# A change to a kernel

A Trainium2 kernel in raw Bass. Each change is traced through the code before it is run; then its result is given, and at the end why.

## The inputs

From the reference program:

~~~python
kernel_name = 'mk_adj_resnorm_d1_adj_r2_b901a1'
_drawn_inputs = setup_inputs
def setup_inputs(seed: int=0):
    np.random.seed(seed)
    _w = jnp.asarray
    def _rec_inputs():
        import jax
        import jax.numpy as jnp
        _gk = jax.random.key(seed)
        x = -1.394e-06 + 0.9999 * jax.random.normal(jax.random.fold_in(_gk, 1), (4096, 256), jnp.float32)
        _a = jax.random.bernoulli(jax.random.fold_in(_gk, 2), 0.000488281, (4096, 4096))
        _a = jnp.logical_or(_a, jnp.eye(4096, dtype=bool))
        adj = _a
        return (x, adj)
    x, adj = _rec_inputs()
    def _L0_gnn_setup():
        import jax, jax.numpy as jnp
        import numpy as np
        import math
        N = 4096
        D_IN = 256
        LOCAL_D = 256
        GLOBAL_D = 256
        key = jax.random.key(seed)
        ks = jax.random.split(key, 16)
        s = 1.0 / math.sqrt(D_IN)
        adj = jax.random.bernoulli(ks[0], 0.01, (N, N))
        adj = adj | jnp.eye(N, dtype=bool)
        return {'adj_matrix': adj, 'x': jax.random.normal(ks[1], (N, D_IN), jnp.float32), 'masked_x': jax.random.normal(ks[2], (N, D_IN), jnp.float32), 'Wlq': jax.random.normal(ks[3], (D_IN, LOCAL_D), jnp.float32) * s, 'Wlk': jax.random.normal(ks[4], (D_IN, LOCAL_D), jnp.float32) * s, 'Wlv': jax.random.normal(ks[5], (D_IN, D_IN), jnp.float32) * s, 'blv': jax.random.normal(ks[6], (D_IN,), jnp.float32) * 0.01, 'Wgq': jax.random.normal(ks[7], (D_IN, GLOBAL_D), jnp.float32) * s, 'Wgk': jax.random.normal(ks[8], (D_IN, GLOBAL_D), jnp.float32) * s, 'Wgv': jax.random.normal(ks[9], (D_IN, D_IN), jnp.float32) * s, 'bgv': jax.random.normal(ks[10], (D_IN,), jnp.float32) * 0.01, 'Wes': jax.random.normal(ks[11], (D_IN, 1), jnp.float32) * s, 'Wev': jax.random.normal(ks[12], (D_IN, D_IN), jnp.float32) * s, 'bev': jax.random.normal(ks[13], (D_IN,), jnp.float32) * 0.01}
    _L0_gnn_all = _L0_gnn_setup()
    _L0_gnn_in = {k: v for k, v in _L0_gnn_all.items() if k in ('masked_x', 'Wlq', 'Wlk', 'Wlv', 'blv', 'Wgq', 'Wgk', 'Wgv', 'bgv', 'Wes', 'Wev', 'bev')}
    del _L0_gnn_all
    return {'x': x, 'adj': adj, 'L0_gnn_masked_x': _L0_gnn_in['masked_x'], 'L0_gnn_Wlq': _L0_gnn_in['Wlq'], 'L0_gnn_Wlk': _L0_gnn_in['Wlk'], 'L0_gnn_Wlv': _L0_gnn_in['Wlv'], 'L0_gnn_blv': _L0_gnn_in['blv'], 'L0_gnn_Wgq': _L0_gnn_in['Wgq'], 'L0_gnn_Wgk': _L0_gnn_in['Wgk'], 'L0_gnn_Wgv': _L0_gnn_in['Wgv'], 'L0_gnn_bgv': _L0_gnn_in['bgv'], 'L0_gnn_Wes': _L0_gnn_in['Wes'], 'L0_gnn_Wev': _L0_gnn_in['Wev'], 'L0_gnn_bev': _L0_gnn_in['bev']}
def setup_inputs(seed=0):
    import zlib
    import numpy as np
    out = dict(_drawn_inputs(seed))
    spreads = {}
    factors = {'L0_gnn_blv': 8.0,
     'L0_gnn_Wgq': 8.0,
     'L0_gnn_Wgk': 8.0,
     'L0_gnn_Wgv': 24.336,
     'L0_gnn_bgv': 33.996,
     'L0_gnn_bev': 33.413}
    for name, (base, spread) in spreads.items():
        noise = np.random.default_rng([zlib.crc32(name.encode()), seed]).standard_normal(out[name].shape)
        drawn = base * np.exp(spread * noise) if base else spread * noise
        out[name] = jnp.asarray(drawn.astype(out[name].dtype))
    for name, factor in factors.items():
        out[name] = (out[name] * factor).astype(out[name].dtype)
    return out
~~~

## The kernel

This version passes the check below. Parts that the changes do not touch are left out, as marked.

~~~python
import numpy as np
import concourse.bass as bass
from concourse import mybir
from contextlib import ExitStack
F32 = mybir.dt.float32
F16 = mybir.dt.float16
I32 = mybir.dt.int32
U32 = mybir.dt.uint32
U16 = mybir.dt.uint16
U8 = mybir.dt.uint8
ALU = mybir.AluOpType
ACT = mybir.ActivationFunctionType
AX = mybir.AxisListType
N = 4096
D = 256
P = 128
H = D // P
TILES = N // P
GROUP = 512
GROUPS = N // GROUP
CHUNKS = GROUP // P
MASKED = -1000000000.0
UNLISTED = -1.0e30
SURE = 9.0e8
SCALE = 1.0 / 16.0
EPS = 1e-05
G = 8
NG = TILES // G
PAIRS = TILES // 2
WORDS = 256
SLOTS = 16
LEVELS = 2
LISTED = GROUP - P
LC = LISTED // P
CENTRE = 2048.0
EXPONENT = 0x7F800000
STEPS_OF_GROUP = 53
AHEAD = 4
EARLY = 6
ROWS = 8
def build(nc, x, adj, masked_x, Wlq, Wlk, Wlv, blv, Wgq, Wgk, Wgv, bgv, Wes, Wev, bev, out):
    ctx = ExitStack()
    with ctx:
        def sb(name, shape, dt=F32):
            return ctx.enter_context(nc.sbuf_tensor(name, shape, dt))
        def sem(name):
            return ctx.enter_context(nc.semaphore(name))
# ... lines 48 to 51 left out
        x_all = sb("x_all", [P, TILES, D])
# ... lines 53 to 58 left out
        w = {k: sb(k, [P, H, D]) for k in ("wlq", "wlk", "wlv", "wgq", "wgk", "wgv")}
        xT = [sb(f"xT{i}", [P, H, GROUP]) for i in range(2)]
        wT = {k: halves(v) for k, v in (("wlq", xT[0][:, 0, :]), ("wlk", xT[0][:, 1, :]), ("wgq", xT[1][:, 0, :]))}
        A = sb("A", [P, H, D])
        wevx = sb("wevx", [P, H, D + 2])
        blv_b = sb("blv_b", [P, D])
        bev_b = sb("bev_b", [P, D])
        bgv_b = sb("bgv_b", [P, D])
        gV_b = sb("gV_b", [P, D])
        three = sb("three", [3, D])
        ident = sb("ident", [P, P])
        verdict = sb("verdict", [P, 4])
        general_i = sb("general_i", [P, 1], I32)
        before = sb("before", [P, P])
        ones = sb("ones", [P, P])
        mean_col = sb("mean_col", [P, 1])
        eps_col = sb("eps_col", [P, 1])
        power = sb("power", [P, 1])
        word_row = sb("word_row", [P, WORDS])
# ... lines 78 to 105 left out
        R = sb("R", [P, G, SLOTS + 2], F16)
# ... lines 107 to 120 left out
        E_early = [x_all[:, 2 * i:2 * i + 2, :].rearrange("p t d -> p (t d)")[:, 0:D + 2] for i in range(EARLY - 3)]
        mT = sb("mT", [P, H, P])
        TT = [sb(f"TT{i}", [P, H * P]) for i in range(2)]
        idx_t = [sb(f"idx_t{i}", [P, LC], U32) for i in range(AHEAD)]
        E = [sb(f"E{i}", [P, D + 2]) for i in range(AHEAD)]
        em = [sb(f"em{i}", [P, 1]) for i in range(2)]
        bias = [sb(f"bias{i}", [P, GROUP]) for i in range(2)]
        S = [sb(f"S{i}", [P, GROUP]) for i in range(2)]
        PT = [sb(f"PT{i}", [P, CHUNKS, P]) for i in range(2)]
        stT = [sb(f"stT{i}", [3, P]) for i in range(2)]
        OT = [sb(f"OT{i}", [P, H, P]) for i in range(2)]
        mT_early = [halves(S[i // 2][:, i % 2 * D:(i % 2 + 1) * D]) if i < 4 else PT[0][:, (i - 4) * H:(i - 3) * H, :] for i in range(EARLY)]
        mx = [sb(f"mx{i}", [P, 1]) for i in range(2)]
        negm = [sb(f"negm{i}", [P, 1]) for i in range(AHEAD)]
        st = [sb(f"st{i}", [P, 8]) for i in range(AHEAD)]
        acc = [sb(f"acc{i}", [P, D]) for i in range(2)]
        acc2 = [sb(f"acc2{i}", [P, D]) for i in range(2)]
        y = [sb(f"y{i}", [P, D]) for i in range(2)]
        o_t = [sb(f"o_t{i}", [P, D]) for i in range(2)]
        stats = [sb(f"stats{i}", [P, 6]) for i in range(2)]
        mv = [sb(f"mv{i}", [P, 2]) for i in range(2)]
        ve = [sb(f"ve{i}", [P, 1]) for i in range(2)]
        rstd = [sb(f"rstd{i}", [P, 1]) for i in range(2)]
        bank = [ctx.enter_context(nc.psum_tensor(f"bank{i}", [P, 512], F32)) for i in range(8)]
        S_ = {}
        def s(name):
            if name not in S_:
                S_[name] = sem("s_" + name)
            return S_[name]
        for n in ("w w1 x const gconst own zeroed or1 or2 or3 code top decode counts offs R masks G idx "
                  "wT wTc prod prodc xsum passed_v passed_p mTp mT TTp TT Ep E em stp stT "
                  "idxc bias xTp xT Sp Sm negm exp PTp PT OTp OT Wp ep acc y st pw norm verdict verdictp").split():
            s(n)
        nW = 10 * 16
        def loaded(name, t, buf, of, dmas=1):
            return 16 * dmas // of * (t - buf) + 16 * dmas
        for i in range(2):
            s(f"out{i}")
        for i in range(4):
            s(f"adj{i}")
            s(f"x{i}")
        for i in range(AHEAD):
            s(f"gath{i}")
        for i in range(ROWS):
            s(f"rows{i}")
        LEAD = 4
        LAG = 2
        def TT_of(t, k):
            return TT_early[t] if isinstance(t, int) and t < EARLY - 1 else TT[k % 2]
        def E_of(t, k):
            return E_early[t] if isinstance(t, int) and t < EARLY - 3 else E[k % AHEAD]
        def values_of(t):
            if isinstance(t, int) and t < EARLY - 2:
                return {-2: [3], -1: [4, 5]}.get(t, [])
            return [t + 2] if tile(t + 2) else []
        def early(t):
            return isinstance(t, int) and t < EARLY
        def tile(t):
            return not isinstance(t, int) or 0 <= t < TILES
        def listed(g):
            return not isinstance(g, int) or g < NG
        def some_wait(n):
            return not isinstance(n, int) or n > 0
        def schedule(eng, step):
            for j in range(G):
                step(0, j - LEAD, j, (j + G - LEAD) % G)
            with eng.Fori(1, NG - 1) as g:
                for j in range(G):
                    step(g, G * g + (j - LEAD), j, (j + G - LEAD) % G)
            for j in range(G + LEAD + LAG):
                step(NG - 1, G * (NG - 1) - LEAD + j, j, (j + G - LEAD) % G)
# ... lines 192 to 194 left out
        def _(sp):
            def load_pair(p, buf):
                sp.dma_start((adj_p + adj_first)[buf][:, :, :], adj[bass.ts(p, 2 * P), :].rearrange("(j p) n -> p j n", p=P)).then_inc(s(f"adj{buf}"), 16)
            def rows_in(t, r):
                sp.dma_start(m_row[r], masked_x[bass.ts(t, P), :]).then_inc(s(f"rows{r}"), 16)
                sp.dma_start(x_own[r], x[bass.ts(t, P), :]).then_inc(s(f"rows{r}"), 16)
# ... lines 201 to 206 left out
                rows_in(t, t)
            load_pair(3, 3)
            for q in range(4):
                ts = slice(q * TILES // 4, (q + 1) * TILES // 4)
                sp.dma_start(x_all[:, ts, :], rows(x)[:, ts, :]).then_inc(s(f"x{q}"), 16)
            for name, a in (("wlv", Wlv), ("wgk", Wgk), ("wgv", Wgv)):
                sp.dma_start(w[name][:, :, :], half(a)).then_inc(s("w"), 16)
            sp.dma_start(wevx[:, :, 0:D], half(Wev)).then_inc(s("w"), 16)
            sp.dma_start(wevx[:, :, D + 1:D + 2], half(Wes), allow_slow_non_contiguous=True).then_inc(s("w"), 16)
            for i, a in ((1, bev), (2, blv)):
                sp.dma_start(three[i:i + 1, :], a.rearrange("(a n) -> a n", a=1)).then_inc(s("w"), 16)
            for b, a in ((blv_b, blv), (bev_b, bev), (bgv_b, bgv)):
                sp.dma_start(b[:, 0:D], a.rearrange("(a n) -> a n", a=1).broadcast_to([P, D])).then_inc(s("w"), 16)
            def step(g, t, j, k):
                if tile(t + 5) and not early(t + 5):
                    if some_wait(t - 2):
                        sp.wait_ge(s("norm"), t - 2)
                    rows_in(t + 5, (k + 5) % ROWS)
                first = (g + 1) * (G // 2)
                if listed(g + 1) and j == 0:
                    sp.wait_ge(s("or1"), first)
                    load_pair(first, 0)
                    load_pair(first + 1, 1)
                elif listed(g + 1) and j < G // 2 - 1:
                    sp.wait_ge(s("or1"), first + j)
                    load_pair(first + j + 1, (j + 1) % 2)
                if tile(t - 2):
                    sp.wait_ge(s("norm"), t - 1)
                    sp.dma_start(out[bass.ts(t - 2, P), :], o_t[k % 2][:, :]).then_inc(s(f"out{k % 2}"), 16)
# ... lines 236 to 239 left out
        def _(pool):
            g_ = nc.gpsimd
            g_.memset(ident[:, :], 0.0).then_inc(s("gconst"), 1)
            g_.memset(ones[:, :], 1.0).then_inc(s("gconst"), 1)
            g_.memset(zero_blk[:, :], 0).then_inc(s("gconst"), 1)
            g_.iota(word_row[:, :], [[1, WORDS]], base=0, channel_multiplier=0, allow_small_or_imprecise_dtypes=True).then_inc(s("gconst"), 1)
            pool.wait_ge(s("gconst"), 4)
            def own_block(p, j, buf):
                t = 2 * p + j
                a = (adj_p + adj_first)[buf]
                blk = a[:, j, bass.ts(t, P)]
                g_.tensor_copy(one(mask_own[:, bass.ts(t, 1), :]), blk).then_inc(s("own"), 1)
                pool.wait_ge(s("own"), t + 1)
                pool.sem_inc(s("passed_p"), 1)
                g_.tensor_copy(a[:, j, :].bitcast(U32)[:, bass.ts(t, P // 4)], zero_blk[:, :]).then_inc(s("zeroed"), 1)
            def own_blocks(p, buf, first=False):
                pool.wait_ge(s(f"adj{buf}"), 16 if first else loaded("adj", p - 2, buf, 2))
                pool.sem_inc(s("passed_p"), 1)
                for j in range(2):
                    own_block(p, j, buf)
# ... lines 260 to 262 left out
            g_.affine_select(out=before[:, :], in_=ones[:, :], compare_op=ALU.is_gt, fill=0.0,
                             base=0, pattern=[[1, P]], channel_multiplier=-1).then_inc(s("const"), 1)
            g_.memset(mean_col[:, :], 1.0 / N).then_inc(s("const"), 1)
            g_.memset(eps_col[:, :], EPS).then_inc(s("const"), 1)
            g_.memset(power[:, :], -0.5).then_inc(s("const"), 1)
            g_.iota(place_row[:, :], [[1, LISTED]], base=0, channel_multiplier=0, allow_small_or_imprecise_dtypes=True).then_inc(s("const"), 1)
            g_.iota(place_col[:, :, :], [[0, G], [P, LC], [0, 2]], base=0, channel_multiplier=1, allow_small_or_imprecise_dtypes=True).then_inc(s("const"), 1)
            g_.iota(slot_row[:, :], [[1, SLOTS // 2]], base=0, channel_multiplier=0, allow_small_or_imprecise_dtypes=True).then_inc(s("const"), 1)
            for p in range(1, G // 2):
                own_blocks(p, p, first=True)
            for i in range(2):
                pool.wait_ge(s(f"x{2 * i}"), 16)
                pool.wait_ge(s(f"x{2 * i + 1}"), 16)
                g_.tensor_tensor(x_all[:, 16 * i:16 * i + 8, :], x_all[:, 16 * i:16 * i + 8, :], x_all[:, 16 * i + 8:16 * i + 16, :], ALU.add).then_inc(s("xsum"), 1)
            def step(g, t, j, k):
                if tile(t + 3):
                    r = (k + 3) % AHEAD
                    if j:
                        pool.wait_ge(s("idx"), g + 1)
                    if some_wait(t):
                        pool.wait_ge(s("OTp"), t)
                    pool.sem_inc(s("passed_p"), 1)
                    g_.tensor_copy(idx_t[r][:, :], one(idx_all[:, bass.ts(t + 3, 1), :])).then_inc(s("idxc"), 1)
                    pool.wait_ge(s("idxc"), t + 4)
                    pool.sem_inc(s("passed_p"), 1)
                    for c in range(LC):
                        g_.indirect_dma_start(out=x_list[r][:, c, :], out_offset=None, in_=x,
                                              in_offset=bass.IndirectOffsetOnAxis(ap=idx_t[r][:, c:c + 1], axis=0),
                                              bounds_check=N - 1).then_inc(s(f"gath{r}"), 16)
                if tile(t - 1):
                    b = (k + 1) % 2
                    pool.wait_ge(s("st"), 2 * t)
                    g_.tensor_tensor(ve[b][:, :], mv[b][:, 1:2], eps_col[:, :], ALU.add).then_inc(s("pw"), 1)
                    pool.wait_ge(s("pw"), 2 * t - 1)
                    g_.tensor_tensor(rstd[b][:, :], ve[b][:, :], power[:, :], ALU.pow).then_inc(s("pw"), 1)
                if listed(g + 1) and j < G // 2:
                    own_blocks((g + 1) * (G // 2) + j, j % 2)
            schedule(pool, step)
        @block.scalar
        def _(act):
            a_ = nc.scalar
            for i, k in enumerate(("wlq", "wlk", "wgq")):
                act.wait_ge(s("wT"), i + 1)
                a_.copy(wT[k][:, :, :], halves(bank[5 + i][:, :])).then_inc(s("wTc"), 1)
            act.wait_ge(s("prod"), 1)
            a_.mul(A[:, :, :], halves(bank[3][:, :]), SCALE).then_inc(s("prodc"), 1)
            for t in range(EARLY):
                act.wait_ge(s("mTp"), t + 1)
                a_.copy(mT_early[t], halves(bank[6][:, 0:H * P])).then_inc(s("mT"), 1)
                act.wait_ge(s("TTp"), t + 1)
                a_.copy(TT_of(t, t)[:, :], bank[6][:, 0:H * P]).then_inc(s("TT"), 1)
            act.wait_ge(s("prod"), 2)
            for h in range(H):
                a_.copy(xbarB[:, h, :], bank[1 + h][:, 0:1].broadcast_to([P, P])).then_inc(s("prodc"), 1)
            act.wait_ge(s("prod"), 3)
            a_.copy(gKT[:, :], bank[3][:, 0:H]).then_inc(s("prodc"), 1)
            act.wait_ge(s("prod"), 4)
            a_.copy(three[0:1, :], bank[0][0:1, 0:D]).then_inc(s("prodc"), 1)
            a_.copy(gV_b[:, :], bank[0][:, 0:D]).then_inc(s("prodc"), 1)
            act.wait_ge(s("prod"), 5)
            act.wait_ge(s("w"), nW)
            a_.mul(wevx[:, :, D], bank[4][:, 0:H], SCALE).then_inc(s("prodc"), 1)
            for t in range(EARLY - 3):
                act.wait_ge(s("Ep"), t + 1)
                a_.copy(E_of(t, t)[:, :], bank[6][:, 0:D + 2]).then_inc(s("E"), 1)
            def step(g, t, j, k):
                if tile(t):
                    act.wait_ge(s("PTp"), t + 1)
                    a_.copy(PT[k % 2][:, :, :], bank[3][:, :].rearrange("p (c q) -> p c q", c=CHUNKS)).then_inc(s("PT"), 1)
                if tile(t + 2):
                    b = k % 2
                    if some_wait(t + 1):
                        act.wait_ge(s("Sm"), t + 1)
                    else:
                        act.wait_ge(s("masks"), 1)
                    a_.activation(bias[b][:, 0:P], one(mask_own[:, bass.ts(t + 2, 1), :]), ACT.Copy, scale=-UNLISTED, bias=UNLISTED).then_inc(s("bias"), 1)
                    a_.activation(bias[b][:, P:GROUP], one(mask_list[:, bass.ts(t + 2, 1), :]), ACT.Copy, scale=-UNLISTED, bias=UNLISTED).then_inc(s("bias"), 1)
                if tile(t + 2) and not early(t + 2):
                    act.wait_ge(s("mTp"), t + 3)
                    a_.copy(mT[:, :, :], halves(bank[6][:, 0:H * P])).then_inc(s("mT"), 1)
                if tile(t):
                    act.wait_ge(s("stp"), t + 1)
                    a_.copy(stT[k % 2][:, :], bank[4][0:3, 2 * P:3 * P]).then_inc(s("stT"), 1)
                if tile(t + 1):
                    r = (k + 1) % AHEAD
                    b = (k + 1) % 2
                    act.wait_ge(s("negm"), t + 2)
                    a_.activation(S[b][:, :], S[b][:, :], ACT.Exp, bias=negm[r][:, 0:1], accum_out=st[r][:, 2:3]).then_inc(s("exp"), 1)
                    a_.activation(st[r][:, 0:2], E_of(t + 1, k + 1)[:, D:D + 2], ACT.Exp, bias=negm[r][:, 0:1]).then_inc(s("exp"), 1)
                if tile(t + 2):
                    b = k % 2
                    for h in range(H):
                        act.wait_ge(s("xTp"), 2 * (t + 2) + h + 1)
                        a_.copy(xT[b][:, h, :], bank[h][:, :]).then_inc(s("xT"), 1)
                if tile(t + 2) and not early(t + 2):
                    b = k % 2
                    act.wait_ge(s("TTp"), t + 3)
                    a_.copy(TT[b][:, :], bank[6][:, 0:H * P]).then_inc(s("TT"), 1)
                if tile(t):
                    b = k % 2
                    act.wait_ge(s("OTp"), t + 1)
                    a_.copy(OT[b][:, :, :], halves(bank[4][:, 0:H * P])).then_inc(s("OT"), 1)
                for v in values_of(t):
                    act.wait_ge(s("Ep"), v + 1)
                    if not early(v):
                        act.wait_ge(s("acc"), v - 3)
                    a_.copy(E[v % AHEAD if isinstance(v, int) else (k + 2) % AHEAD][:, :], bank[6][:, 0:D + 2]).then_inc(s("E"), 1)
            schedule(act, step)
        @block.vector
        def _(dve):
            v_ = nc.vector
            def pack(g, i):
                if True:
# ... lines 376 to 387 left out
                    v_.scalar_tensor_tensor(code[:, :, :], or3[:, :, :].bitcast(U16), 256.0,
                                            word_row[:, :].unsqueeze(1).broadcast_to([P, 2, WORDS]),
                                            ALU.mult, ALU.add).then_inc(s("code"), 1)
                    dve.wait_ge(s("code"), p + 1)
                    dve.sem_inc(s("passed_v"), 1)
# ... lines 393 to 396 left out
            def decode(g):
# ... lines 398 to 403 left out
                dve.wait_ge(s("decode"), base + 2)
                v_.tensor_scalar(bits[:, 0, :], word_i[:, :], 2.0, None, ALU.mult).then_inc(s("decode"), 1)
                for l in range(LEVELS):
                    dve.wait_ge(s("decode"), base + 4 + 2 * l)
# ... lines 408 to 425 left out
                dve.sem_inc(s("passed_v"), 1)
# ... lines 427 to 440 left out
            def masks(g):
# ... lines 442 to 445 left out
                v_.tensor_copy(R[:, :, SLOTS], bank[7][:, 0:G]).then_inc(s("decode"), 1)
                v_.tensor_tensor(R[:, :, SLOTS + 1], bank[7][:, 0:G], n2[:, :, 0], ALU.add).then_inc(s("R"), 1)
                v_.tensor_scalar(mxt[:, :], bank[7][:, G:2 * G], -float(LISTED), None, ALU.add).then_inc(s("decode"), 1)
                k += 9
                dve.wait_ge(s("decode"), base + k)
# ... lines 451 to 458 left out
            def select(g):
# ... lines 460 to 469 left out
                dve.wait_ge(s("decode"), base + k)
                v_.tensor_tensor(hitk[:, :, :], hit[:, :, :], gk[:, :, 0:SLOTS], ALU.mult).then_inc(s("decode"), 1)
                k += 1
                dve.wait_ge(s("decode"), base + k)
                v_.reduce_sum(keyf[:, :], hitk[:, :, :], axis=AX.X).then_inc(s("decode"), 1)
                k += 1
                dve.wait_ge(s("decode"), base + k)
                v_.tensor_scalar(keyg[:, :], keyf[:, :], CENTRE - 1.0, 0.0, ALU.add, ALU.max).then_inc(s("decode"), 1)
                k += 1
                dve.wait_ge(s("decode"), base + k)
# ... lines 480 to 486 left out
            select(0)
            def scores(t, b, r, Et):
                dve.wait_ge(s("E"), t + 1)
                v_.tensor_tensor(em[b][:, :], Et[:, D:D + 1], Et[:, D + 1:D + 2], ALU.max).then_inc(s("em"), 1)
                dve.wait_ge(s("bias"), 2 * t + 2)
                dve.wait_ge(s("Sp"), t + 1)
                if some_wait(t - 1):
                    dve.wait_ge(s("PTp"), t - 1)
                dve.sem_inc(s("passed_v"), 1)
                v_.tensor_tensor_reduce(out=S[b][:, :], in0=bank[2][:, :], in1=bias[b][:, :], scale=1.0, scalar=-3.0e38,
                                        op0=ALU.add, op1=ALU.max, accum_out=mx[b][:, 0:1]).then_inc(s("Sm"), 1)
                dve.wait_ge(s("Sm"), t + 1)
                dve.wait_ge(s("em"), t + 1)
                v_.tensor_scalar(negm[r][:, :], mx[b][:, :], em[b][:, :], -1.0, ALU.max, ALU.mult).then_inc(s("negm"), 1)
            def epilogue(t, j, Et):
                b, r, q = j % 2, j % AHEAD, j % ROWS
                dve.wait_ge(s("exp"), 2 * t + 2)
                v_.reduce_sum(st[r][:, 3:4], st[r][:, 0:3], axis=AX.X).then_inc(s("ep"), 1)
                v_.tensor_copy(one(negm_all[:, bass.ts(t, 1), :]), negm[r][:, :]).then_inc(s("ep"), 1)
                dve.wait_ge(s("ep"), 3 * t + 1)
                v_.reciprocal(st[r][:, 4:5], st[r][:, 3:4]).then_inc(s("ep"), 1)
                dve.wait_ge(s("Wp"), t + 1)
                v_.scalar_tensor_tensor(acc[b][:, :], Et[:, 0:D], st[r][:, 1:2], bank[5][:, 0:D], ALU.mult, ALU.add).then_inc(s("acc"), 1)
                dve.wait_ge(s("acc"), t + 1)
                dve.wait_ge(s("ep"), 3 * t + 3)
                dve.wait_ge(s(f"rows{q}"), loaded("rows", t, q, ROWS, 2))
                v_.scalar_tensor_tensor(acc2[b][:, :], acc[b][:, :], st[r][:, 4:5], m_row[q], ALU.mult, ALU.max).then_inc(s("y"), 1)
                dve.wait_ge(s("y"), 2 * t + 1)
                v_.tensor_tensor(y[b][:, :], acc2[b][:, :], x_own[q], ALU.add).then_inc(s("y"), 1)
                if tile(t - 1):
                    normalise(t - 1, (j + 1) % 2)
                dve.wait_ge(s("y"), 2 * t + 2)
                dve.sem_inc(s("passed_v"), 1)
                v_.bn_stats(stats[b][:, :], y[b][:, :]).then_inc(s("st"), 1)
                dve.wait_ge(s("st"), 2 * t + 1)
                dve.sem_inc(s("passed_v"), 1)
                v_.bn_aggr(mv[b][:, :], stats[b][:, :]).then_inc(s("st"), 1)
            def normalise(t, b):
                dve.wait_ge(s("pw"), 2 * t + 2)
                if some_wait(t - 1):
                    dve.wait_ge(s(f"out{b}"), 8 * (t - b))
                v_.tensor_scalar(o_t[b][:, :], y[b][:, :], mv[b][:, 0:1], rstd[b][:, :], ALU.subtract, ALU.mult).then_inc(s("norm"), 1)
            def step(g, t, j, k):
                if tile(t + 1):
                    scores(t + 1, (k + 1) % 2, (k + 1) % AHEAD, E_of(t + 1, k + 1))
                if tile(t - 1):
                    epilogue(t - 1, (k + 7) % ROWS, E_of(t - 1, k + 3))
                elif isinstance(t, int) and t == TILES + 1:
                    normalise(TILES - 1, (TILES - 1) % 2)
                if j == 0 and some_wait(g):
                    select(g)
                if listed(g + 1):
                    if 1 <= j <= G // 2:
                        pack(g + 1, j - 1)
                    elif j == G - 3:
                        decode(g + 1)
                    elif j == G - 2:
                        compact(g + 1)
                    elif j == G - 1:
                        masks(g + 1)
# ... lines 547 to 550 left out
            dve.wait_ge(s("verdict"), 2)
            v_.tensor_scalar(verdict[:, 2:3], verdict[:, 1:2], -SURE, verdict[:, 0:1], ALU.add, ALU.max).then_inc(s("verdict"), 1)
            dve.wait_ge(s("verdict"), 3)
            v_.tensor_scalar(verdict[:, 3:4], verdict[:, 2:3], 0.0, None, ALU.is_gt).then_inc(s("verdict"), 1)
# ... lines 555 to 557 left out
        def _(pe):
# ... lines 559 to 561 left out
            for i, k in enumerate(("wlq", "wlk", "wgq")):
                for d in range(H):
                    for c in range(H):
                        last = t_.transpose(bank[5 + i][:, c * D + d * P:c * D + (d + 1) * P],
                                            w[k][:, d, c * P:(c + 1) * P], ident[:, :])
                last.then_inc(s("wT"), 1)
            pe.wait_ge(s("wTc"), 2)
            for d in range(H):
                for c in range(H):
                    last = t_.matmul(bank[3][:, d * D:(d + 1) * D], wT["wlq"][:, c, d * P:(d + 1) * P],
                                     wT["wlk"][:, c, :], start=(c == 0), stop=(c == H - 1))
            last.then_inc(s("prod"), 1)
            pe.wait_ge(s("prodc"), 1)
            def starts(g):
                pe.wait_ge(s("counts"), g + 1)
                t_.matmul(bank[7][:, 0:G], before[:, :], n_row[:, :], start=True, stop=True)
                t_.matmul(bank[7][:, G:2 * G], ones[:, :], n_row[:, :], start=True, stop=True).then_inc(s("offs"), 1)
            def slots(g):
                pe.wait_ge(s("R"), g + 1)
                pe.wait_ge(s("masks"), g + 1)
                for t in range(G):
                    for c in range(LC):
                        o = (t * LC + c) * 20
                        last = t_.matmul(bank[7][:, o:o + SLOTS + 2],
                                         one(mask_list[:, bass.ts(g * G + t, 1), c * P:(c + 1) * P]),
                                         R[:, t, :], start=True, stop=True)
                last.then_inc(s("G"), 1)
            def masked_transposed(t, q):
                pe.wait_ge(s(f"rows{q}"), loaded("rows", t, q, ROWS, 2))
                if some_wait(t):
                    pe.wait_ge(s("TT" if early(t) else "E"), t)
                for h in range(H):
                    ins = t_.transpose(bank[6][:, h * P:(h + 1) * P], m_row[q][:, h * P:(h + 1) * P], ident[:, :])
                ins.then_inc(s("mTp"), 1)
            def masked_keys(t, mT=mT):
                pe.wait_ge(s("mT"), t + 1)
                for o in range(H):
                    for h in range(H):
                        ins = t_.matmul(bank[6][:, o * P:(o + 1) * P], A[:, h, o * P:(o + 1) * P], mT[:, h, :],
                                        start=(h == 0), stop=(h == H - 1))
                ins.then_inc(s("TTp"), 1)
            def masked_values(t, mT=mT):
                if early(t) and t:
                    pe.wait_ge(s("E"), t)
                else:
                    pe.wait_ge(s("TT"), EARLY if early(t) else t + 1)
                for h in range(H):
                    ins = t_.matmul(bank[6][:, 0:D + 2], mT[:, h, :], wevx[:, h, :], start=(h == 0), stop=(h == H - 1))
                ins.then_inc(s("Ep"), 1)
            for t in range(EARLY):
                masked_transposed(t, t)
                masked_keys(t, mT_early[t])
            for i in range(2):
                pe.wait_ge(s("xsum"), i + 1)
                for t in range(8):
                    for h in range(H):
                        last = t_.matmul(bank[1 + h][:, 0:1], x_all[:, 16 * i + t, h * P:(h + 1) * P], mean_col[:, :],
                                         start=(i + t == 0), stop=(i + t == 8))
                if i == 0:
                    starts(0)
            last.then_inc(s("prod"), 1)
            slots(0)
            pe.wait_ge(s("w"), nW)
            pe.wait_ge(s("prodc"), 3)
            for c in range(H):
                for h in range(H):
                    last = t_.matmul(bank[3][:, c:c + 1], w["wgk"][:, h, c * P:(c + 1) * P], xbarB[:, h, 0:1],
                                     start=(h == 0), stop=(h == H - 1))
            last.then_inc(s("prod"), 1)
            for h in range(H):
                t_.matmul(bank[0][:, 0:D], xbarB[:, h, :], w["wgv"][:, h, :], start=(h == 0), stop=False)
            t_.matmul(bank[0][:, 0:D], ones[0:1, :], bgv_b[0:1, :], start=False, stop=True).then_inc(s("prod"), 1)
            pe.wait_ge(s("prodc"), 4)
            for h in range(H):
                for c in range(H):
                    last = t_.matmul(bank[4][:, h:h + 1], wT["wgq"][:, c, h * P:(h + 1) * P], gKT[:, c:c + 1],
                                     start=(c == 0), stop=(c == H - 1))
            last.then_inc(s("prod"), 1)
            pe.wait_ge(s("prodc"), 7)
            for t in range(EARLY - 3):
                masked_values(t, mT_early[t])
            def step(g, t, j, k):
                if tile(t):
                    b = k % 2
                    pe.wait_ge(s("exp"), 2 * t + 1)
                    if some_wait(t):
                        pe.wait_ge(s("PT"), t)
                    for c in range(CHUNKS):
                        ins = t_.transpose(bank[3][:, c * P:(c + 1) * P], S[b][:, c * P:(c + 1) * P], ident[:, :])
                    ins.then_inc(s("PTp"), 1)
                if tile(t + 1):
                    b = (k + 1) % 2
                    pe.wait_ge(s("TT"), t + 2)
                    pe.wait_ge(s("xT"), 2 * t + 4)
                    if some_wait(t + 1):
                        pe.wait_ge(s("Sm"), t + 1)
                    for h in range(H):
                        ins = t_.matmul(bank[2][:, :], TT_of(t + 1, k + 1)[:, h * P:(h + 1) * P], xT[b][:, h, :], start=(h == 0), stop=(h == H - 1))
                    ins.then_inc(s("Sp"), 1)
                if tile(t - 1):
                    pe.wait_ge(s("OT"), t)
                    pe.wait_ge(s("stT"), t)
                    if some_wait(t - 1):
                        pe.wait_ge(s("acc"), t - 1)
                    t_.matmul(bank[5][:, 0:D], stT[(k + 1) % 2][:, :], three[:, :], start=True, stop=False)
                    for h in range(H):
                        ins = t_.matmul(bank[5][:, 0:D], OT[(k + 1) % 2][:, h, :], w["wlv"][:, h, :], start=False, stop=(h == H - 1))
                    ins.then_inc(s("Wp"), 1)
                if tile(t):
                    pe.wait_ge(s("exp"), 2 * t + 2)
                    t_.transpose(bank[4][0:3, 2 * P:3 * P], st[k % AHEAD][:, 0:3], ident[:, :]).then_inc(s("stp"), 1)
                if tile(t + 2):
                    q, r = (k + 2) % ROWS, (k + 2) % AHEAD
                    if not early(t + 2):
                        masked_transposed(t + 2, q)
                    pe.wait_ge(s(f"gath{r}"), loaded("gath", t + 2, r, AHEAD, LC))
                    for h in range(H):
                        if some_wait(t + 2):
                            pe.wait_ge(s("xT"), 2 * t + h + 3)
                        t_.transpose(bank[h][:, 0:P], x_own[q][:, h * P:(h + 1) * P], ident[:, :])
                        for c in range(LC):
                            ins = t_.transpose(bank[h][:, (c + 1) * P:(c + 2) * P], x_list[r][:, c, h * P:(h + 1) * P], ident[:, :])
                        ins.then_inc(s("xTp"), 1)
                    if not early(t + 2):
                        masked_keys(t + 2)
                if j == G - 1 and listed(g + 1):
                    starts(g + 1)
                elif j == 0 and some_wait(g):
                    slots(g)
                if tile(t):
                    q, r, b = k, k % AHEAD, k % 2
                    pe.wait_ge(s("PT"), t + 1)
                    pe.wait_ge(s("stT"), t + 1)
                    for h in range(H):
                        t_.matmul(bank[4][:, h * P:(h + 1) * P], x_own[q][:, h * P:(h + 1) * P], PT[b][:, 0, :], start=True, stop=False)
                        for c in range(LC):
                            ins = t_.matmul(bank[4][:, h * P:(h + 1) * P], x_list[r][:, c, h * P:(h + 1) * P], PT[b][:, c + 1, :],
                                            start=False, stop=(c == LC - 1))
                    ins.then_inc(s("OTp"), 1)
                for v in values_of(t):
                    masked_values(v, mT_early[v] if early(v) else mT)
            schedule(pe, step)
            pe.wait_ge(s("verdict"), 4)
            t_.matmul(bank[7][:, 0:1], ones[:, :], verdict[:, 3:4], start=True, stop=True).then_inc(s("verdictp"), 1)
        block_ctx.__exit__(None, None, None)
        xT_all = area[:, :, :]
# ... lines 708 to 717 left out
        def _(sp):
            general = sp.value_load(general_i[0:1, 0:1], min_val=0, max_val=P)
            with sp.If(general != 0):
                for q in range(4):
                    ts = slice(q * TILES // 4, (q + 1) * TILES // 4)
                    sp.dma_start(x_all[:, ts, :], rows(x)[:, ts, :]).then_inc(s("g_x"), 16)
                sp.dma_start(adj_g, adj[0:P, :]).then_inc(s("g_adj"), 16)
                sp.dma_start(m_g, masked_x[0:P, :]).then_inc(s("g_m"), 16)
# ... lines 726 to 735 left out
        @gblock.gpsimd
        def _(pool):
            g_ = nc.gpsimd
            general = pool.value_load(general_i[0:1, 0:1], min_val=0, max_val=P)
            with pool.If(general != 0):
                g_.memset(Sg, MASKED).then_inc(s("g_fill"), 1)
                with pool.Fori(0, TILES) as t:
                    pool.wait_ge(s("g_y"), 4 * t + 4)
                    g_.tensor_tensor(ve_g[:, :], mv_g[:, 1:2], eps_col[:, :], ALU.add).then_inc(s("g_pw"), 1)
                    pool.wait_ge(s("g_pw"), 2 * t + 1)
                    g_.tensor_tensor(rstd_g[:, :], ve_g[:, :], power[:, :], ALU.pow).then_inc(s("g_pw"), 1)
                    pool.wait_ge(s("g_PTp"), t * GROUPS + GROUPS)
                    pool.sem_inc(s("passed_p"), 1)
                    g_.memset(Sg, MASKED).then_inc(s("g_fill"), 1)
# ... lines 750 to 782 left out
                        dve.sem_inc(s("passed_v"), 1)
# ... lines 784 to 814 left out
                    dve.sem_inc(s("passed_v"), 1)
                    v_.bn_stats(stats_g[:, :], y_g[:, :]).then_inc(s("g_y"), 1)
                    dve.wait_ge(s("g_y"), 4 * t + 3)
                    dve.sem_inc(s("passed_v"), 1)
# ... lines 819 to 858 left out
                    def transposes(g):
                        if g >= 2:
                            pe.wait_ge(s("g_PT"), t * GROUPS + g - 1)
                        for c in range(CHUNKS):
                            k = g * GROUP + c * P
                            last = t_.transpose(bank[2 + g % 2][:, c * P:(c + 1) * P], Sg[:, k:k + P], ident[:, :])
                        last.then_inc(s("g_PTp"), 1)
                    def products(g):
                        pe.wait_ge(s("g_PT"), t * GROUPS + g + 1)
                        for c in range(CHUNKS):
                            last = t_.matmul(bank[6][:, 0:D], PT_g[g % 2][:, c, :], x_all[:, g * CHUNKS + c, 0:D],
                                             start=(g == 0 and c == 0), stop=(g == GROUPS - 1 and c == CHUNKS - 1))
                        last.then_inc(s("g_PV"), 1)
# ... lines 872 to 885 left out
_INS = ["x", "adj", "L0_gnn_masked_x", "L0_gnn_Wlq", "L0_gnn_Wlk", "L0_gnn_Wlv", "L0_gnn_blv", "L0_gnn_Wgq",
        "L0_gnn_Wgk", "L0_gnn_Wgv", "L0_gnn_bgv", "L0_gnn_Wes", "L0_gnn_Wev", "L0_gnn_bev"]
def kernel(**inputs):
# ... lines 889 to 892 left out
    for name in _INS:
        a = np.ascontiguousarray(inputs[name])
        arrays[f"in_{name}"] = a
        args.append(nc.dram_tensor(f"in_{name}", a.shape, mybir.dt.from_np(a.dtype), kind="ExternalInput").ap())
    args.append(nc.dram_tensor("out_rows", (N, D), F32, kind="ExternalOutput").ap())
# ... lines 898 to 901 left out
~~~

## The check

Each version is built for the chip and then run in the instruction-level simulator with its race detector on. The run must end, and the outputs must be finite and agree with the reference within bounds. A version can fail by a data race, a semaphore race, a deadlock, NaN or inf, wrong values, a read of memory that it has not written, or a refusal by the build. The simulator fills memory that was never written with NaN and refuses most reads of bytes that still belong to an earlier tile.

## Change 1, to the kernel above

~~~diff
--- before.py
+++ after.py
@@ -65,7 +65,6 @@
         bev_b = sb("bev_b", [P, D])
         bgv_b = sb("bgv_b", [P, D])
         gV_b = sb("gV_b", [P, D])
-        three = sb("three", [3, D])
         ident = sb("ident", [P, P])
         verdict = sb("verdict", [P, 4])
         general_i = sb("general_i", [P, 1], I32)
@@ -127,7 +126,7 @@
         bias = [sb(f"bias{i}", [P, GROUP]) for i in range(2)]
         S = [sb(f"S{i}", [P, GROUP]) for i in range(2)]
         PT = [sb(f"PT{i}", [P, CHUNKS, P]) for i in range(2)]
-        stT = [sb(f"stT{i}", [3, P]) for i in range(2)]
+        parts = [[x_all[:, 2 * EARLY + 3 * i + n, :] for n in range(3)] for i in range(2)]
         OT = [sb(f"OT{i}", [P, H, P]) for i in range(2)]
         mT_early = [halves(S[i // 2][:, i % 2 * D:(i % 2 + 1) * D]) if i < 4 else PT[0][:, (i - 4) * H:(i - 3) * H, :] for i in range(EARLY)]
         mx = [sb(f"mx{i}", [P, 1]) for i in range(2)]
@@ -148,10 +147,10 @@
                 S_[name] = sem("s_" + name)
             return S_[name]
         for n in ("w w1 x const gconst own zeroed or1 or2 or3 code top decode counts offs R masks G idx "
-                  "wT wTc prod prodc xsum passed_v passed_p mTp mT TTp TT Ep E em stp stT "
+                  "wT wTc prod prodc xsum passed_v passed_p mTp mT TTp TT Ep E em part parts Eb "
                   "idxc bias xTp xT Sp Sm negm exp PTp PT OTp OT Wp ep acc y st pw norm verdict verdictp").split():
             s(n)
-        nW = 10 * 16
+        nW = 8 * 16
         def loaded(name, t, buf, of, dmas=1):
             return 16 * dmas // of * (t - buf) + 16 * dmas
         for i in range(2):
@@ -213,8 +212,6 @@
                 sp.dma_start(w[name][:, :, :], half(a)).then_inc(s("w"), 16)
             sp.dma_start(wevx[:, :, 0:D], half(Wev)).then_inc(s("w"), 16)
             sp.dma_start(wevx[:, :, D + 1:D + 2], half(Wes), allow_slow_non_contiguous=True).then_inc(s("w"), 16)
-            for i, a in ((1, bev), (2, blv)):
-                sp.dma_start(three[i:i + 1, :], a.rearrange("(a n) -> a n", a=1)).then_inc(s("w"), 16)
             for b, a in ((blv_b, blv), (bev_b, bev), (bgv_b, bgv)):
                 sp.dma_start(b[:, 0:D], a.rearrange("(a n) -> a n", a=1).broadcast_to([P, D])).then_inc(s("w"), 16)
             def step(g, t, j, k):
@@ -275,6 +272,10 @@
                 pool.wait_ge(s(f"x{2 * i + 1}"), 16)
                 g_.tensor_tensor(x_all[:, 16 * i:16 * i + 8, :], x_all[:, 16 * i:16 * i + 8, :], x_all[:, 16 * i + 8:16 * i + 16, :], ALU.add).then_inc(s("xsum"), 1)
             def step(g, t, j, k):
+                if tile(t + 1):
+                    Et = E_of(t + 1, k + 1)
+                    pool.wait_ge(s("E"), t + 2)
+                    g_.tensor_tensor(Et[:, 0:D], Et[:, 0:D], bev_b[:, :], ALU.add).then_inc(s("Eb"), 1)
                 if tile(t + 3):
                     r = (k + 3) % AHEAD
                     if j:
@@ -289,6 +290,13 @@
                         g_.indirect_dma_start(out=x_list[r][:, c, :], out_offset=None, in_=x,
                                               in_offset=bass.IndirectOffsetOnAxis(ap=idx_t[r][:, c:c + 1], axis=0),
                                               bounds_check=N - 1).then_inc(s(f"gath{r}"), 16)
+                if tile(t):
+                    b = k % 2
+                    pool.wait_ge(s("part"), 3 * t + 2)
+                    g_.tensor_tensor(parts[b][0], parts[b][0], parts[b][1], ALU.add).then_inc(s("parts"), 1)
+                    pool.wait_ge(s("parts"), 2 * t + 1)
+                    pool.wait_ge(s("part"), 3 * t + 3)
+                    g_.tensor_tensor(parts[b][0], parts[b][0], parts[b][2], ALU.add).then_inc(s("parts"), 1)
                 if tile(t - 1):
                     b = (k + 1) % 2
                     pool.wait_ge(s("st"), 2 * t)
@@ -317,7 +325,6 @@
             act.wait_ge(s("prod"), 3)
             a_.copy(gKT[:, :], bank[3][:, 0:H]).then_inc(s("prodc"), 1)
             act.wait_ge(s("prod"), 4)
-            a_.copy(three[0:1, :], bank[0][0:1, 0:D]).then_inc(s("prodc"), 1)
             a_.copy(gV_b[:, :], bank[0][:, 0:D]).then_inc(s("prodc"), 1)
             act.wait_ge(s("prod"), 5)
             act.wait_ge(s("w"), nW)
@@ -340,15 +347,19 @@
                 if tile(t + 2) and not early(t + 2):
                     act.wait_ge(s("mTp"), t + 3)
                     a_.copy(mT[:, :, :], halves(bank[6][:, 0:H * P])).then_inc(s("mT"), 1)
-                if tile(t):
-                    act.wait_ge(s("stp"), t + 1)
-                    a_.copy(stT[k % 2][:, :], bank[4][0:3, 2 * P:3 * P]).then_inc(s("stT"), 1)
                 if tile(t + 1):
                     r = (k + 1) % AHEAD
                     b = (k + 1) % 2
                     act.wait_ge(s("negm"), t + 2)
                     a_.activation(S[b][:, :], S[b][:, :], ACT.Exp, bias=negm[r][:, 0:1], accum_out=st[r][:, 2:3]).then_inc(s("exp"), 1)
                     a_.activation(st[r][:, 0:2], E_of(t + 1, k + 1)[:, D:D + 2], ACT.Exp, bias=negm[r][:, 0:1]).then_inc(s("exp"), 1)
+                    act.wait_ge(s("exp"), 2 * t + 4)
+                    if some_wait(t):
+                        act.wait_ge(s("acc"), t)
+                    a_.mul(parts[b][0], blv_b[:, :], st[r][:, 2:3]).then_inc(s("part"), 1)
+                    a_.mul(parts[b][1], gV_b[:, :], st[r][:, 0:1]).then_inc(s("part"), 1)
+                    act.wait_ge(s("Eb"), t + 2)
+                    a_.mul(parts[b][2], E_of(t + 1, k + 1)[:, 0:D], st[r][:, 1:2]).then_inc(s("part"), 1)
                 if tile(t + 2):
                     b = k % 2
                     for h in range(H):
@@ -498,15 +509,16 @@
                 dve.wait_ge(s("Sm"), t + 1)
                 dve.wait_ge(s("em"), t + 1)
                 v_.tensor_scalar(negm[r][:, :], mx[b][:, :], em[b][:, :], -1.0, ALU.max, ALU.mult).then_inc(s("negm"), 1)
-            def epilogue(t, j, Et):
+            def epilogue(t, j):
                 b, r, q = j % 2, j % AHEAD, j % ROWS
                 dve.wait_ge(s("exp"), 2 * t + 2)
                 v_.reduce_sum(st[r][:, 3:4], st[r][:, 0:3], axis=AX.X).then_inc(s("ep"), 1)
                 v_.tensor_copy(one(negm_all[:, bass.ts(t, 1), :]), negm[r][:, :]).then_inc(s("ep"), 1)
                 dve.wait_ge(s("ep"), 3 * t + 1)
                 v_.reciprocal(st[r][:, 4:5], st[r][:, 3:4]).then_inc(s("ep"), 1)
+                dve.wait_ge(s("parts"), 2 * t + 2)
                 dve.wait_ge(s("Wp"), t + 1)
-                v_.scalar_tensor_tensor(acc[b][:, :], Et[:, 0:D], st[r][:, 1:2], bank[5][:, 0:D], ALU.mult, ALU.add).then_inc(s("acc"), 1)
+                v_.tensor_tensor(acc[b][:, :], parts[b][0], bank[5][:, 0:D], ALU.add).then_inc(s("acc"), 1)
                 dve.wait_ge(s("acc"), t + 1)
                 dve.wait_ge(s("ep"), 3 * t + 3)
                 dve.wait_ge(s(f"rows{q}"), loaded("rows", t, q, ROWS, 2))
@@ -530,7 +542,7 @@
                 if tile(t + 1):
                     scores(t + 1, (k + 1) % 2, (k + 1) % AHEAD, E_of(t + 1, k + 1))
                 if tile(t - 1):
-                    epilogue(t - 1, (k + 7) % ROWS, E_of(t - 1, k + 3))
+                    epilogue(t - 1, (k + 7) % ROWS)
                 elif isinstance(t, int) and t == TILES + 1:
                     normalise(TILES - 1, (TILES - 1) % 2)
                 if j == 0 and some_wait(g):
@@ -637,7 +649,7 @@
                     last = t_.matmul(bank[4][:, h:h + 1], wT["wgq"][:, c, h * P:(h + 1) * P], gKT[:, c:c + 1],
                                      start=(c == 0), stop=(c == H - 1))
             last.then_inc(s("prod"), 1)
-            pe.wait_ge(s("prodc"), 7)
+            pe.wait_ge(s("prodc"), 6)
             for t in range(EARLY - 3):
                 masked_values(t, mT_early[t])
             def step(g, t, j, k):
@@ -660,16 +672,11 @@
                     ins.then_inc(s("Sp"), 1)
                 if tile(t - 1):
                     pe.wait_ge(s("OT"), t)
-                    pe.wait_ge(s("stT"), t)
                     if some_wait(t - 1):
                         pe.wait_ge(s("acc"), t - 1)
-                    t_.matmul(bank[5][:, 0:D], stT[(k + 1) % 2][:, :], three[:, :], start=True, stop=False)
-                    for h in range(H):
-                        ins = t_.matmul(bank[5][:, 0:D], OT[(k + 1) % 2][:, h, :], w["wlv"][:, h, :], start=False, stop=(h == H - 1))
+                    for h in range(H):
+                        ins = t_.matmul(bank[5][:, 0:D], OT[(k + 1) % 2][:, h, :], w["wlv"][:, h, :], start=(h == 0), stop=(h == H - 1))
                     ins.then_inc(s("Wp"), 1)
-                if tile(t):
-                    pe.wait_ge(s("exp"), 2 * t + 2)
-                    t_.transpose(bank[4][0:3, 2 * P:3 * P], st[k % AHEAD][:, 0:3], ident[:, :]).then_inc(s("stp"), 1)
                 if tile(t + 2):
                     q, r = (k + 2) % ROWS, (k + 2) % AHEAD
                     if not early(t + 2):
@@ -691,7 +698,8 @@
                 if tile(t):
                     q, r, b = k, k % AHEAD, k % 2
                     pe.wait_ge(s("PT"), t + 1)
-                    pe.wait_ge(s("stT"), t + 1)
+                    if some_wait(t):
+                        pe.wait_ge(s("OT"), t)
                     for h in range(H):
                         t_.matmul(bank[4][:, h * P:(h + 1) * P], x_own[q][:, h * P:(h + 1) * P], PT[b][:, 0, :], start=True, stop=False)
                         for c in range(LC):
~~~

### Trace

1. Hunks in order.
 - `three` and `stT` go. `parts[i][n]` is `x_all` tile 12+3i+n, so tiles 12–14 and 15–17, each [128, 256] F32.
 - Semaphores `stp` and `stT` go; `part`, `parts`, `Eb` come. `nW` becomes 128 and two `w` DMAs go.
 - Pool adds `bev_b` into `E[:, 0:D]` (`Eb`) and sums three partial products (`parts`).
 - ACT drops the copies to `three` and `stT`, and gains three `mul`s per tile (`part`).
 - DVE's `epilogue` adds `parts[b][0]` to bank 5.
 - PE waits `prodc` 6, drops the three-row matmul and the bank 4 transpose, and waits `OT` t before the bank 4 matmuls.

2. Arithmetic. The old rows of `three` were gV, bev, blv, weighted by st columns 0, 1, 2, plus E·st1. The new sum is blv·st2 + gV·st0 + (E+bev)·st1. The formulas agree. In bank 5 the `h == 0` matmul now carries `start`, so the group's bits are cleared by its first member, as the Trainium skill's PSUM page asks.

3. Counts. The `w` DMAs are wlv, wgk, wgv, Wev, Wes and three broadcasts: 8, so 128 is the full total. `prodc` is A 1, xbarB 2–3, gKT 4, gV_b 5, wevx 6. The PE waits of 1, 3, 4 and 6 match these.

4. Are tiles 12–17 of `x_all` free when ACT first writes them? Pool waits all four `x{q}` loads before the second `xsum`; it reads tiles 8–15 and 24–31 as second operands. PE reads tiles 0–7 and 16–23 into banks 1 and 2, which includes 16 and 17, and then raises `prod` to 2. ACT does `act.wait_ge(s("prod"), 2)` long before any part. So loads, pool reads and PE reads are all behind the first `mul`. `E_early` covers tiles 0–5 only. The general branch reloads `x_all` after `block_ctx.__exit__`. Lines 107–120 are left out, so another view of `x_all` there cannot be ruled out.

5. Are the constants visible to their new readers?
 - `blv_b`: ACT itself waits `w` ≥ nW.
 - `bev_b`: pool has no `w` wait, but it waits `E` ≥ t+2, at least 1. That E comes after ACT's `w` wait, so the load has landed.
 - `gV_b`: ACT wrote it itself, and queue order alone would not settle the read. PE waits `prodc` 6, all six increments, before the first `Ep`, and ACT waits `Ep`. The write is complete.

6. ACT at step t handles tile t+1. The columns of st come from two `exp` activations; `act.wait_ge(s("exp"), 2 * t + 4)` covers both, since tile t+1 ends at 2(t+1)+2. For tile 0 (t=-1) the value is 2; for tile 31 (t=30) it is 64. The scale operand of `mul` is a [128,1] per-partition column, and the ScalarE page allows such a scale pointer. All operands are in SBUF.

7. Reuse of `parts[b]`. Tile t+1 reuses the slot of tile t-1. ACT waits `acc` ≥ t, which is tile t-1's add done. That add waited `parts` ≥ 2(t-1)+2 = 2t, so both pool adds had finished. Trips: tile 0 and tile 1 take fresh slots without a wait; tile 2 (t=1) waits `acc` 1; tile 16 waits 15; tile 31 waits 30. No early overwrite exists.

8. Pool's sums. For tile t the `part` counts are 3t+1, 3t+2, 3t+3, all raised by ACT, whose queue is strict FIFO. The wait at 3t+2 therefore means the first two products, and 3t+3 the third. The in-place second add waits `parts` 2t+1, which closes the GpSimd read after write. Can later increments meet an earlier wait? Tile t+2 in the same slot is held by `acc`, and tile t+1's increments follow tile t's in order.

9. In-place addition on E. Pool waits `E` t+2 for tile t+1 and writes columns 0:256. DVE's `em` and ACT's exponential read columns 256 and 257, which are disjoint. ACT's third `mul` waits `Eb` t+2, which is the right count for tile t+1. The slot is overwritten by tile v after `acc` v-3, meaning tile v-4's add: that add follows `parts`, which follows `part` and `Eb`. Tile 7 over tile 3 in E[3] waits `acc` 4. Tile 6 takes E[2] fresh, because tile 2 used `E_early`. Slot numbers agree: both engines use `E_of(t + 1, k + 1)`.

10. Removed PE waits. Bank 4 for tile t is overwritten only after `OT` ≥ t, the ACT copy of tile t-1. For t=0 the earlier ACT read of bank 4 was `prodc` 6, awaited. Bank 5 still waits `acc` t-1, and its first use follows `wTc` 2. `PT[b]` has its own wait. PE no longer reads st; overwriting st four tiles later is behind `negm`, which DVE raises after earlier epilogues whose sums it awaited through `ep`, while ACT's own reads of that tile ended before its `acc`, awaited in earlier steps.

11. Can the new waits form a cycle? ACT step t needs `acc` t from DVE step t, which needs `Wp` t from PE step t, `parts` 2t from pool step t-1, and `exp` 2t from ACT step t-2. PE reaches `Wp` t after `exp` 2t+1, `xT` 2t+4 and `OT` t, all from ACT step t-1. Pool step t-1 needs `E` t+1 (ACT step t-2, or earlier for the first tiles), `part` 3t (ACT step t-2) and `st` 2(t-1) (DVE step t-1). `Eb` t+2 for ACT step t is at the head of pool step t, behind pool step t-1. Every edge goes back at least one step or to an earlier point in the same step.

12. Start and group edge. At t=-1, j=3, pool raises `Eb` 1 from early E before its `own_blocks`. The preceding step j=2 waits for pair 6, whose load needs DVE's pack at j=1, before `scores(0)`. In a middle group, pool's `idx` g+1 wait at j=1 needs `select(g)` at DVE step j=0; that epilogue needs the preceding pool step's parts. At the end pool's tile(t) runs to 31 and the last `parts` is 64, which DVE asks for at t=32. The interior of `select`, `pack`, `decode` and `masks` is left out, but the diff does not touch it.

13. Space falls by two small buffers, and the DVE add takes one PSUM and one SBUF input, which is legal.

14. Weighing: no printed line leaves a fault. The riskiest new access is ACT's write into `x_all` tiles 15–17, closed at first use by `act.wait_ge(s("prod"), 2)` and on reuse by `act.wait_ge(s("acc"), t)`. The remaining doubt is a hidden alias of those tiles. The forecast is a pass.

Verdict before the run: it passes the check (chance of passing: 84 in 100).

### Result

The version passed the check.

## Why change 1 passed

A near version failed with a data race:

~~~text
RaceCondition: Single-core race (core 0)
READ(st0) without proper synchronization with prior op WRITE(st0) which is Activation instruction #33, but this READ is only synchronized with Activation instructions through #32.
Prior Instruction I-1490 : ACT Activation out=[dt.float32@st0_set:[[8, 128], [1, 2]]] in=[dt.float32@x_all_set+256:[[8192, 128], [1, 2]], dt.float32@negm0_set:[[1, 128], [1, 1]], 1, 0] func=ActivationFunctionType.Exp  update:S[s_exp]++1
[cut]
~~~

From that version to this one (the hunks that bear on the fault; 3 others are left out):

~~~diff
--- before.py
+++ after.py
@@ -354,5 +354,5 @@
                     a_.activation(S[b][:, :], S[b][:, :], ACT.Exp, bias=negm[r][:, 0:1], accum_out=st[r][:, 2:3]).then_inc(s("exp"), 1)
                     a_.activation(st[r][:, 0:2], E_of(t + 1, k + 1)[:, D:D + 2], ACT.Exp, bias=negm[r][:, 0:1]).then_inc(s("exp"), 1)
-                    act.wait_ge(s("exp"), 2 * t + 3)
+                    act.wait_ge(s("exp"), 2 * t + 4)
                     if some_wait(t):
                         act.wait_ge(s("acc"), t)
~~~

The easiest place to break is ACT's own read of `st[r]`. Two activations write that tile's columns. The first gives column 2 through `accum_out=st[r][:, 2:3]`; the second writes `st[r][:, 0:2]`. Each raises `exp`, so for tile t+1 they bring it to 2t+3 and 2t+4. The three new `mul`s take these columns as scales.

`act.wait_ge(s("exp"), 2 * t + 4)` waits for both writers. The near version had `2 * t + 3`, which covers only the first. Its message names the prior write as an ACT Exp into `st0` with two elements per partition, reading `x_all_set+256`: the second activation of tile 0 on `E_early`. It says synchronization reached #32 and not #33. For t = -1 the near wait is 1 where 2 is needed. The printed part of the message leaves the reader unnamed; it is likely `a_.mul(parts[b][1], gV_b[:, :], st[r][:, 0:1])`, the next use of those columns.

The deciding rule comes from the message and the code: sharing ACT's queue does not make the write visible. The VectorE page agrees in kind, reporting a ScalarE accumulator output read stale as the next op's scale. Here another `mul` sits between, and that spacing on a chip is not run.

Buffer reuse rests on `act.wait_ge(s("acc"), t)`, and first use of `x_all` tiles 12 to 17 on `act.wait_ge(s("prod"), 2)`.

The trace in hindsight. The forecast was right. Step 6 decided it: it counted both `exp` increments, 2 for tile 0 and 64 for tile 31, exactly the point where the near version raced. Step 13 is false in "two small buffers": the diff removes three tensors, `three`, `stT0` and `stT1`. The other recounted values hold, among them `nW` 128, `prodc` 6, `acc` 1, 15 and 30 in step 7, and `parts` 64 in step 12. Steps 4 and 14 left open a hidden alias of the `x_all` tiles; the run shows no such conflict in the simulator. Step 12 set aside the unprinted interiors of `select`, `pack`, `decode` and `masks`, and the pass agrees for this run.

To carry over. When a change makes an engine read, as a scale operand, columns that two of its own earlier instructions wrote, count the increments of both writers and check that the wait reaches the last one, even on the same queue.
